# A change to a kernel

A Trainium2 kernel in raw Bass. Each change is traced through the code before it is run; then its result is given, and at the end why.

## The inputs

From the reference program:

~~~python
kernel_name = 'mk_adj_ffn_d4_adj_r2_65ee2d'
~~~

The reference program's inputs, by name, type and shape:

~~~text
x: float32 [16, 512, 128]
adj: float32 [512, 512]
L0_gnn_Wg0: float32 [128, 128]
L0_gnn_bg0: float32 [128]
L0_gnn_Wg1: float32 [128, 128]
L0_gnn_bg1: float32 [128]
L0_gnn_Wih: float32 [4, 512, 128]
L0_gnn_Whh: float32 [4, 512, 128]
L0_gnn_bih: float32 [4, 512]
L0_gnn_bhh: float32 [4, 512]
L0_ffn_Wg: float32 [8, 128]
L0_ffn_bg: float32 [8]
L0_ffn_W1: float32 [8, 512, 128]
L0_ffn_b1: float32 [8, 512]
L0_ffn_W2: float32 [8, 128, 512]
L0_ffn_b2: float32 [8, 128]
L1_gnn_alpha_train: float32 [512]
L1_gnn_w: float32 [128, 128]
L1_gnn_d: float32 [128]
L1_gnn_fc_in_w: float32 [128, 128]
L1_gnn_fc_in_b: float32 [128]
L1_ffn_Wr: float32 [128, 8]
L1_ffn_br: float32 [8]
L1_ffn_W1: float32 [8, 128, 256]
L1_ffn_b1: float32 [8, 256]
L1_ffn_W2: float32 [8, 256, 128]
L1_ffn_b2: float32 [8, 128]
L1_ffn_gamma: float32 [128]
L1_ffn_beta: float32 [128]
L2_gnn_W1: float32 [128, 128]
L2_gnn_b1: float32 [128]
L2_gnn_W2: float32 [128, 128]
L2_gnn_b2: float32 [128]
L2_ffn_Wg: float32 [128, 8]
L2_ffn_bg: float32 [8]
L2_ffn_bias: float32 [8]
L2_ffn_W1: float32 [8, 128, 256]
L2_ffn_b1: float32 [8, 256]
L2_ffn_W2: float32 [8, 256, 128]
L2_ffn_b2: float32 [8, 128]
L3_gnn_W_lin: float32 [128, 128]
L3_gnn_W_val: float32 [128, 128]
L3_gnn_a: float32 [4, 32]
L3_gnn_W_out: float32 [128, 128]
L3_gnn_src: int32 [256]
L3_gnn_dst: int32 [256]
L3_ffn_gamma: float32 [128]
L3_ffn_beta: float32 [128]
L3_ffn_Wr: float32 [128, 8]
L3_ffn_br: float32 [8]
L3_ffn_W1: float32 [8, 128, 256]
L3_ffn_b1: float32 [8, 256]
L3_ffn_W2: float32 [8, 256, 128]
L3_ffn_b2: float32 [8, 128]
~~~

## The kernel

This version passes the check below. Parts that the changes do not touch are left out, as marked.

~~~python
import math
from contextlib import ExitStack
import concourse.bass as bass
import numpy as np
from concourse import mybir
F32 = mybir.dt.float32
BF16 = mybir.dt.bfloat16
ALU = mybir.AluOpType
ACT = mybir.ActivationFunctionType
AX = mybir.AxisListType
P = 128
N = 512
NB = N // P
ds = bass.ds
# ... lines 15 to 30 left out
class Count:
    def __init__(self):
        self.n = 0
    def next(self):
        self.n += 1
        return self.n
    def restart(self):
        self.n = 0
def constants(nc, sb, C):
    C.ident = sb("ident", [P, P])
    C.ones = sb("ones", [P, P])
    C.zero = sb("zero", [P, 1])
    C.lneps = sb("lneps", [P, 1])
# ... lines 44 to 55 left out
def tridiagonalize(nc, C, adj_d, adjT_d, V, G, ER, DR, also):
# ... lines 57 to 59 left out
    with ExitStack() as ctx:
        def sb(name, shape, dt=F32):
            return ctx.enter_context(nc.sbuf_tensor("h_" + name, shape, dt))
        signal = ctx.enter_context(Signals(nc))
        def sem(name):
            return signal("h_" + name)
        A = sb("A", [P, NB, EDGE])
        AT = sb("AT", [P, NB, N])
# ... lines 68 to 101 left out
        ax = ctx.enter_context(nc.psum_tensor("h_ax", [P, NB, 3], F32))
# ... lines 103 to 105 left out
        loaded, made, ch, also_in = sem("loaded"), sem("masks_made"), sem("chain"), sem("also_in")
        root_in, root_out = sem("root_in"), sem("root_out")
        diag_in, row_out, row_sb = sem("diag_in"), sem("row_out"), sem("row_sb")
        ax_out = sem("ax_out")
        part_in, tot_out, dots_out = sem("part_in"), sem("tot_out"), sem("dots_out")
        sums_in, sr_out = sem("sums_in"), sem("sr_out")
        masks_in, scaled_in, scaled_out, kept = sem("masks_in"), sem("scaled_in"), sem("scaled_out"), sem("kept")
# ... lines 113 to 460 left out
def eigenvectors(nc, C, G, ER, DR, V, U, UT, begin):
    NS = 15
    ROUNDS = 4
    CH = 16
    W = NB * NS
    LEAF = 16
    HALF = N // 2
    CHUNKS = HALF // CH
    GRID = 4.0 / (P * W + 1)
    JS = 32
    with ExitStack() as zctx:
# ... lines 472 to 474 left out
        def sem(name):
            return signal("e_" + name)
        made, ch, root_in, root_out = sem("made"), sem("chain"), sem("root_in"), sem("root_out")
        D, E2, ES, t1, pos = keep("D", [P, N]), keep("E2", [P, N]), keep("ES", [P, N]), keep("t1", [P, N]), keep("pos", [P, N])
# ... lines 479 to 483 left out
            def sb(name, shape, dt=F32):
                return fctx.enter_context(nc.sbuf_tensor("e_" + name, shape, dt))
            rad, t2, jrow = sb("rad0", [P, N]), sb("t20", [P, N]), sb("jrow", [P, N])
            stepi = sb("stepi", [P, NB, NS])
            X, u, CNT = sb("X", [P, W]), sb("u", [P, 2, W]), sb("CNT", [P, W])
# ... lines 489 to 786 left out
        with ExitStack() as ctx:
            def sb(name, shape, dt=F32):
                return ctx.enter_context(nc.sbuf_tensor("e_" + name, shape, dt))
# ... lines 790 to 934 left out
            with ExitStack() as sctx:
# ... lines 936 to 938 left out
                ar, va, vb, tt, a2, mh, mx, k1, k2, x1, host, st = [s3(f"w{i}", N // LEAF // 2) for i in range(12)]
                bb, be = s3("bb", N // LEAF // 2), s3("be", N // LEAF // 2)
# ... lines 941 to 1071 left out
        with ExitStack() as ctx:
            def sb(name, shape, dt=F32):
                return ctx.enter_context(nc.sbuf_tensor("q_" + name, shape, dt))
            signal = ctx.enter_context(Signals(nc))
            def sem(name):
                return signal("q_" + name)
            PT = ctx.enter_context(nc.psum_tensor("q_PT", [P, NB, N], F32))
            PG = ctx.enter_context(nc.psum_tensor("q_PG", [P, 4, N], F32))
# ... lines 1080 to 1181 left out
B, S, D, T = 16, 512, 128, 64
# ... lines 1183 to 1186 left out
def load(nc, C, pairs, name="x"):
    with Signals(nc) as signal:
        done = signal(name + "_weights_in")
# ... lines 1190 to 1196 left out
def statistics(nc, C, signal, src, mean, rstd, name, pairs=()):
    with ExitStack() as ctx:
        st = ctx.enter_context(nc.sbuf_tensor(name + "_ln_st", [P, T, 6], F32))
# ... lines 1200 to 1203 left out
        ch, var_in, sd_out = signal(name + "_ln_chain"), signal(name + "_ln_var"), signal(name + "_ln_sd_out")
# ... lines 1205 to 1257 left out
def normalize(nc, dve, ch, done, dst, X, mean, rstd, tile0, n):
    for k in range(n):
        ins = nc.vector.tensor_scalar(dst[:, k, :], X[:, ds(tile0 + k, 1), :].rearrange("p o d -> p (o d)"),
                                      mean[:, ds(tile0 + k, 1)], rstd[:, ds(tile0 + k, 1)], ALU.subtract, ALU.mult)
    return ins
def top2(nc, dve, ch, done, LG, RI, n, rows, W, want_exp):
    V_ = nc.vector
# ... lines 1265 to 1305 left out
class Dense:
# ... lines 1307 to 1309 left out
        self.nc, self.X, self.hs, self.spill = nc, X, hs, spill
        self.slots = B * E * (F // P)
        self.FC = F // P
        def sb(nm, shape, dt=F32):
            return stack.enter_context(nc.sbuf_tensor(f"{name}_{nm}", shape, dt))
        signal = stack.enter_context(Signals(nc))
        def sem(nm):
            return signal(f"{name}_{nm}")
        self.W1, self.W2 = sb("W1", [P, E, F]), sb("W2", [P, E * F // P, D])
        self.b1, self.CB = sb("b1", [P, E * F // P]), sb("CB", [P, T, E])
        self.rows = sb("rows", [P, 2, S])
# ... lines 1321 to 1325 left out
    def front(self, C, w, name):
        nc, X, CB, spill = self.nc, self.X, self.CB, self.spill
        with ExitStack() as ctx:
            def sb(nm, shape, dt=F32):
                return ctx.enter_context(nc.sbuf_tensor(f"{name}_{nm}", shape, dt))
            signal = ctx.enter_context(Signals(nc))
            def sem(nm):
                return signal(f"{name}_{nm}")
            TB = P // E
            Wr, br, RI = sb("Wr", [P, E]), sb("br", [P, E]), sb("RI", [P, E])
            B2 = sb("B2", [P, TB, D])
            mean, rstd = sb("mean", [P, T]), sb("rstd", [P, T])
            XG, xts = sb("XG", [P, 2, GT, D]), sb("xts", [P, 4, S])
            LG, CT = sb("LG", [P, T, E]), sb("CT", [P, T // TB, P])
            W = {k: sb("r_" + k, [P, T])[:, :] for k in ("m", "d", "r", "w1")}
# ... lines 1341 to 1346 left out
            ch, ri_made = sem("ch"), sem("ri_made")
            xg_full, tp_full, xt_full, lg_full = sem("xg_full"), sem("tp_full"), sem("xt_full"), sem("lg_full")
# ... lines 1349 to 1362 left out
            with nc.Block() as block:
# ... lines 1364 to 1371 left out
                def _(dve):
# ... lines 1373 to 1387 left out
                    for k in range(B):
                        dve.wait_ge(b2_out, k + 1)
                        xs = X[:, k * GT:(k + 1) * GT, :].rearrange("p a b -> p (a b)")
# ... lines 1391 to 1405 left out
                def _(pe):
                    for g in range(B + 1):
# ... lines 1408 to 1414 left out
                        if g > 0:
                            pe.wait_ge(xt_full, g)
                            for k in range(GT):
                                at = ((g - 1) * GT + k) * E
# ... lines 1419 to 1426 left out
                    for k in range(B):
                        if k >= 2:
                            pe.wait_ge(b2_added, k - 1)
                        at = k % (TB // GT) * GT
# ... lines 1431 to 1459 left out
    def relu(self, act, s):
        s -= self.FROM_UP
        if 0 <= s < self.slots:
            unit, j = divmod(s, self.FC)
            col = unit % E * self.FC + j
            act.wait_ge(self.h_full, s + 1)
            self.nc.scalar.activation(self.hs[unit % 2][:, j, :], self.hp[s % 3][:, :], ACT.Relu,
                                      bias=self.b1[:, col:col + 1]).then_inc(self.hs_full, 1)
# ... lines 1468 to 1476 left out
def all_experts(nc, C, signal, X, XT, W1, W2, b1, b2, CB, name, F, func):
    NU, UC = E * F // 256, 2
    GT = 4
    with ExitStack() as bctx:
        def sb(nm, shape, dt=F32):
            return bctx.enter_context(nc.sbuf_tensor(f"{name}_{nm}", shape, dt))
        def sem(nm):
            return signal(f"{name}_{nm}")
# ... lines 1485 to 1493 left out
        ch2, warm = sem("ch2"), sem("warm")
        with nc.Block() as block:
            @block.tensor
            def _(pe):
                pe.sem_inc(y_free, 2)
                with pe.Fori(0, B) as g:
                    rows_t = XT[:, ds(g, 1), :].rearrange("p o s -> p (o s)")
                    def up(u):
                        for c in range(UC):
                            col = (u * UC + c) * P
# ... lines 1504 to 1533 left out
            def _(act):
                nc.scalar.activation(CT[:, 0:1], b2[:, 0:1], func).then_inc(warm, 1)
                act.wait_ge(warm, 1)
                with act.Fori(0, B) as g:
                    for u in range(NU):
                        for c in range(UC):
                            act.wait_ge(h_full, 1)
                            act.sem_inc(h_full, -1)
                            nc.scalar.activation(hs[:, u % 2, c, :], hp[:, u % 2, c, :], func,
                                                 bias=b1[:, u * UC + c:u * UC + c + 1]).then_inc(hs_full, 1)
# ... lines 1544 to 1548 left out
            def _(dve):
                V_ = nc.vector
                with dve.Fori(0, B) as g:
# ... lines 1552 to 1570 left out
                    xs = X[:, ds(g * GT, GT), :].rearrange("p a b -> p (a b)")
# ... lines 1572 to 1575 left out
def chosen_experts(nc, C, signal, X, XT, XG, mean, rstd, w, b2, CBT, BS, index, share, YB, name, F, func):
    GT, FC, BUF = 4, F // P, 3
    with ExitStack() as bctx:
        def sb(nm, shape, dt=F32):
            return bctx.enter_context(nc.sbuf_tensor(f"{name}_{nm}", shape, dt))
        def sem(nm):
            return signal(f"{name}_{nm}")
# ... lines 1583 to 1591 left out
        ch2, warm = sem("ch2"), sem("warm")
# ... lines 1593 to 1651 left out
def experts(nc, C, X, w, name, F, func, by_batch=False, affine=False, post=False):
    GT = 4
    with ExitStack() as ctx:
        def sb(nm, shape, dt=F32):
            return ctx.enter_context(nc.sbuf_tensor(f"{name}_{nm}", shape, dt))
        signal = ctx.enter_context(Signals(nc))
        def sem(nm):
            return signal(f"{name}_{nm}")
        if not by_batch:
            W1 = sb("W1", [P, E, F])
            W2 = sb("W2", [P, E * F // P, D])
        b1 = sb("b1", [P, E * F // P])
# ... lines 1664 to 1669 left out
        mean, rstd = sb("mean", [P, T]), sb("rstd", [P, T])
        XG = sb("XG", [P, 2, GT, D])
        xts = sb("xts", [P, 2, S])
        CB = sb("CB", [P, T, E])
        if by_batch:
            FC = F // P
# ... lines 1676 to 1688 left out
        with ExitStack() as actx:
# ... lines 1690 to 1692 left out
            xg_full, xg_free = [sem(f"xg_full{b}") for b in range(2)], [sem(f"xg_free{b}") for b in range(2)]
            tp_full, xt_full = [sem(f"tp_full{b}") for b in range(2)], [sem(f"xt_full{b}") for b in range(2)]
            ch, lg_full = sem("ch"), sem("lg_full")
            with nc.Block() as block:
                @block.vector
                def _(dve):
                    V_ = nc.vector
                    with dve.Fori(0, B // 2) as i:
                        done = Count()
                        for b in range(2):
# ... lines 1703 to 1705 left out
                            if affine:
                                ins.then_inc(ch, 1)
                                dve.wait_ge(ch, done.next())
                                V_.tensor_tensor(XG[:, b], XG[:, b], gm[:, :].unsqueeze(1).broadcast_to([P, GT, D]), ALU.mult).then_inc(ch, 1)
                                dve.wait_ge(ch, done.next())
                                ins = V_.tensor_tensor(XG[:, b], XG[:, b], bt[:, :].unsqueeze(1).broadcast_to([P, GT, D]), ALU.add)
                            ins.then_inc(xg_full[b], 1)
# ... lines 1713 to 1720 left out
                def _(pe):
                    for b in range(2):
                        pe.sem_inc(xg_free[b], 1)
                    with pe.Fori(0, B // 2) as i:
                        for b in range(2):
                            pe.wait_ge(xg_full[b], 1)
                            pe.sem_inc(xg_full[b], -1)
                            for k in range(GT):
                                ins = nc.tensor.transpose(tp[:, b, k * P:(k + 1) * P], XG[:, b, k, :], C.ident[:, :])
                            ins.then_inc(tp_full[b], 1)
                        if not by_batch:
                            for b in range(2):
                                pe.wait_ge(xt_full[b], 1)
                                pe.sem_inc(xt_full[b], -1)
                                for k in range(GT):
                                    ins = nc.tensor.matmul(lp[:, ds((i * 2 + b) * GT * E + k * E, E)], xts[:, b, k * P:(k + 1) * P],
# ... lines 1737 to 1739 left out
                def _(act):
                    with act.Fori(0, B // 2) as i:
                        for b in range(2):
                            act.wait_ge(tp_full[b], 1)
                            act.sem_inc(tp_full[b], -1)
                            ins = nc.scalar.copy(XT[:, ds(i * 2 + b, 1), :].rearrange("p o s -> p (o s)"), tp[:, b, :])
# ... lines 1746 to 1748 left out
            with ExitStack() as rctx:
                rows, n = (B, 1) if by_batch else (P, T)
# ... lines 1751 to 1754 left out
                W = {k: t[0:rows, 0:n] for k, t in tiles.items() if k in ("m", "d", "r", "w1")}
                W |= {k: tiles[k][0:rows, 0:n, :] for k in ("o1", "o2", "l2")}
# ... lines 1757 to 1771 left out
                with nc.Block() as block:
# ... lines 1773 to 1790 left out
                    if by_batch:
                        @block.tensor
                        def _(pe):
# ... lines 1794 to 1798 left out
                            nc.tensor.matmul(pb[0:B, 0:E], C.ones[0:B, 0:B], rw[:, 0, :], start=True, stop=True).then_inc(b_out, 1)
                            pe.wait_ge(b_in, 1)
                            pe.sem_clear(b_in)
                            nc.tensor.matmul(pb[:, 0:2 * P], C.ones[0:B, :], bd[:, :, :, :].rearrange("p c a b -> p (c a b)"),
                                             start=True, stop=True).then_inc(b_out, 1)
                            nc.tensor.transpose(pc8[0:E, 0:B], cbb[:, 0, :], C.ident[0:B, 0:B]).then_inc(b_out, 1)
                    @block.vector
                    def _(dve):
                        V_ = nc.vector
                        done = Count()
# ... lines 1809 to 1813 left out
                        if not by_batch:
                            brb = br[:, :].unsqueeze(1).broadcast_to([P, T, E])
                            V_.tensor_tensor(LG[:, :, :], LG[:, :, :], brb, ALU.add).then_inc(ch, 1)
                            dve.wait_ge(ch, done.next())
                            if "br2" in w:
                                V_.tensor_tensor(LG[:, :, :], LG[:, :, :],
                                                      br2[:, :].unsqueeze(1).broadcast_to([P, T, E]), ALU.add).then_inc(ch, 1)
                                dve.wait_ge(ch, done.next())
                            top2(nc, dve, ch, done, LG[:, :, :], RI, T, P, W, want_exp)
                        else:
                            CAP = float(-(-(B * S * 5) // (4 * E)))
                            def softmax(dst, x):
# ... lines 1826 to 1834 left out
                                V_.tensor_scalar(dst, ex[:, 0, :], c1[:, 2:3], None, ALU.mult).then_inc(ch, 1)
# ... lines 1836 to 1838 left out
                            V_.tensor_scalar(XM[:, :], XM[:, :], 1.0 / S, None, ALU.mult).then_inc(ch, 1)
# ... lines 1840 to 1849 left out
                            V_.tensor_scalar(lb[:, 0, :], pb[0:B, 0:E], float(S), None, ALU.mult).then_inc(ch, 1)
# ... lines 1851 to 1861 left out
                            for c, o in enumerate(("o1", "o2")):
                                V_.tensor_tensor(bd[:, c], bdm[:, :, :], W[o].broadcast_to([B, B, E]), ALU.mult).then_inc(ch, 1)
# ... lines 1864 to 1874 left out
                            for c in range(2):
                                V_.tensor_tensor(pickb[:, c, :, 0:E].rearrange("p b e -> p b e"), chosen[:, c],
                                                 RI[:, :].unsqueeze(1).broadcast_to([P, B, E]), ALU.mult).then_inc(ch, 1)
# ... lines 1878 to 1882 left out
                            for c in range(2):
                                for f in range(FC):
                                    V_.tensor_tensor(pickb[:, c, :, f * E:(f + 1) * E], chosen[:, c],
                                                     b1[:, f::FC].unsqueeze(1).broadcast_to([P, B, E]), ALU.mult).then_inc(ch, 1)
# ... lines 1887 to 1890 left out
                        done.restart()
        if by_batch:
            chosen_experts(nc, C, signal, X, XT, XG, mean, rstd, w, b2, CBT, BS, index, share, YB, name, F, func)
        else:
            all_experts(nc, C, signal, X, XT, W1, W2, b1, b2, CB, name, F, func)
        if post:
            statistics(nc, C, signal, YB, mean, rstd, name + "_post")
            with ExitStack() as pctx:
                ch3 = sem("ch3")
                with nc.Block() as block:
                    @block.vector
                    def _(dve):
                        V_ = nc.vector
                        with dve.Fori(0, B // 4) as i:
                            done = Count()
                            for b in range(4):
                                g, xg = i * 4 + b, XG[:, b % 2]
                                if b >= 2:
                                    dve.wait_ge(ch3, added[b - 2])
                                normalize(nc, dve, ch3, done, xg, YB, mean, rstd, g * GT, GT).then_inc(ch3, 1)
                                dve.wait_ge(ch3, done.next())
                                V_.tensor_tensor(xg, xg, gm[:, :].unsqueeze(1).broadcast_to([P, GT, D]), ALU.mult).then_inc(ch3, 1)
                                dve.wait_ge(ch3, done.next())
                                V_.tensor_tensor(xg, xg, bt[:, :].unsqueeze(1).broadcast_to([P, GT, D]), ALU.add).then_inc(ch3, 1)
                                dve.wait_ge(ch3, done.next())
                                xs = X[:, ds(g * GT, GT), :].rearrange("p a b -> p (a b)")
                                V_.tensor_tensor(xs, xs, flat(xg), ALU.add).then_inc(ch3, 1)
                                added = {**(added if b else {}), b: done.next()}
                            dve.wait_ge(ch3, done.n)
                            dve.sem_clear(ch3)
GT = 4
def diffusion_lstm(nc, C, X, w, adjT_d, name="g0"):
    with ExitStack() as ctx:
        def sb(nm, shape, dt=F32):
            return ctx.enter_context(nc.sbuf_tensor(f"{name}_{nm}", shape, dt))
        signal = ctx.enter_context(Signals(nc))
        def sem(nm):
            return signal(f"{name}_{nm}")
        AT = sb("AT", [P, NB, N])
        W0, W1 = sb("W0", [P, D]), sb("W1", [P, D])
        b0, b1 = sb("b0", [1, D]), sb("b1", [P, D])
        Wih, Whh = sb("Wih", [P, 4, 4 * D]), sb("Whh", [P, 4, 4 * D])
        bih, bhh = sb("bih", [P, 16]), sb("bhh", [P, 16])
        mean, rstd = sb("mean", [P, T]), sb("rstd", [P, T])
        rsum = sb("rsum", [1, N])
# ... lines 1936 to 2113 stand in the diff
        def sb(nm, shape, dt=F32):
            return ctx.enter_context(nc.sbuf_tensor(f"{name}_{nm}", shape, dt))
        signal = ctx.enter_context(Signals(nc))
        def sem(nm):
            return signal(f"{name}_{nm}")
        L1, L1T, L2T = sb("L1", [P, NB, N]), sb("L1T", [P, NB, N]), sb("L2T", [P, NB, N])
        L3, L3T, L6T = sb("L3", [P, NB, N]), sb("L3T", [P, NB, N]), sb("L6T", [P, NB, N])
        al, wT, wTd, dd = sb("al", [P, NB]), sb("wT", [P, D]), sb("wTd", [P, D]), sb("d", [P, 1])
        fcT, fc, fbC = sb("fcT", [P, D]), sb("fc", [P, D]), sb("fbC", [P, 1])
        a16, a78 = sb("a16", [P, NB]), sb("a78", [P, NB])
        R = sb("R", [P, STEPS + 1, D])
        Gm = sb("Gm", [P, STEPS + 1, D])
        Fr = sb("Fr", [1, STEPS + 1, D])
        yrow = sb("yrow", [1, 3, N])
        KC = sb("KC", [P, NB, D])
        mean, rstd = sb("mean", [P, T]), sb("rstd", [P, T])
        statistics(nc, C, signal, X, mean, rstd, name, [(L1[:, :, :], adj_d), (al[:, :], w["alpha"]), (wT[:, :], w["wT"]), (dd[:, :], w["d"]), (fcT[:, :], w["fcT"]),
                  (fc[:, :], w["fc"]), (fbC[:, :], w["bC"])])
        XG = sb("XG", [P, 2, GT, D])
        YT = sb("YT", [P, 2, 3, N])
        UU, VV = sb("UU", [P, NB, D]), sb("VV", [P, NB, D])
        Q = ctx.enter_context(nc.psum_tensor(f"{name}_Q", [P, NB, N], F32))
        TY = ctx.enter_context(nc.psum_tensor(f"{name}_TY", [P, 3, N], F32))
        PR = ctx.enter_context(nc.psum_tensor(f"{name}_PR", [P, N], F32))
        ch, sg = sem("ch"), sem("sg")
        l1_made, l1t_out, l1t_in, l2t_out, l2t_in, l3t_out, l3t_in, l3_out, l3_in, l6t_out, l6t_in = (sem(k) for k in (
            "l1_made", "l1t_out", "l1t_in", "l2t_out", "l2t_in", "l3t_out", "l3t_in", "l3_out", "l3_in", "l6t_out", "l6t_in"))
        wtd_in, r_out, r_in, fr_out, fr_in = sem("wtd_in"), sem("r_out"), sem("r_in"), sem("fr_out"), sem("fr_in")
        row_out, row_in, frow_out = sem("row_out"), sem("row_in"), sem("frow_out")
        with nc.Block() as block:
# ... lines 2144 to 2152 left out
            def _(dve):
                V_ = nc.vector
                done = Count()
                V_.tensor_copy(R[:, 0, :], C.ident[:, :]).then_inc(ch, 1)
# ... lines 2157 to 2165 left out
                for b in range(NB):
# ... lines 2167 to 2169 left out
                    V_.scalar_tensor_tensor(blk, C.ident[:, :], a78[:, b:b + 1], blk, ALU.mult, ALU.add).then_inc(l1_made, 1)
                dve.wait_ge(r_out, 1)
                V_.tensor_scalar(R[:, 1, :], PR[:, 0:D], 1.0 / STEPS, None, ALU.mult).then_inc(r_in, 1)
                for k, (lo, hi) in enumerate(((2, 3), (3, 5), (5, 9))):
# ... lines 2174 to 2190 left out
                for half, (lo, hi) in enumerate(((1, 5), (5, 9))):
# ... lines 2192 to 2209 left out
            def _(pe):
# ... lines 2211 to 2213 left out
                for m in range(NB):
                    for b in range(NB):
                        ins = nc.tensor.transpose(Q[:, m, b * P:(b + 1) * P], L1[:, b, m * P:(m + 1) * P], C.ident[:, :])
# ... lines 2217 to 2235 left out
                for m in range(NB):
                    for b in range(NB):
                        ins = nc.tensor.transpose(Q[:, m, b * P:(b + 1) * P], L3T[:, b, m * P:(m + 1) * P], C.ident[:, :])
# ... lines 2239 to 2253 left out
                for j, MT in ((1, L3T), (2, L6T)):
                    if j == 2:
                        pe.wait_ge(l6t_in, NB)
                    for b in range(NB):
                        ins = nc.tensor.matmul(TY[0:1, j, :], C.ones[:, 0:1], MT[:, b, :], start=(b == 0), stop=(b == NB - 1))
# ... lines 2259 to 2261 left out
        with nc.Block() as block:
            @block.vector
            def _(dve):
                V_ = nc.vector
                done = Count()
                dve.sem_clear(ch)
                normalize(nc, dve, ch, done, XG[:, 0], X, mean, rstd, 0, GT).then_inc(x_full, 1)
                for turn, g in enumerate(range(-1, B)):
                    dve.wait_ge(q_out, turn + 1)
                    V_.tensor_copy(UU[:, :, :], Q[:, :, 2 * D:3 * D]).then_inc(u_in, 1)
                    if g + 2 < B:
                        normalize(nc, dve, ch, done, XG[:, (g + 2) % 2], X, mean, rstd, (g + 2) * GT, GT).then_inc(x_full, 1)
                    xs = X[:, max(g, 0) * GT:(max(g, 0) + 1) * GT, :]
                    if g >= 0:
                        dve.wait_ge(h_free, 1)
                        V_.tensor_tensor(xs, xs, KC[:, :, :], ALU.add).then_inc(ch, 1)
# ... lines 2278 to 2281 left out
                    if g >= 0:
                        dve.wait_ge(ch, done.n)
                        V_.tensor_tensor(xs, xs, Q[:, :, 0:D], ALU.add).then_inc(h_free, 1)
# ... lines 2285 to 2293 left out
            def _(pe):
                for turn, g in enumerate(range(-1, B)):
# ... lines 2296 to 2305 left out
                    if g + 1 < B:
                        pe.wait_ge(x_full, g + 2)
                        for n in range(NB):
                            ins = nc.tensor.transpose(TY[:, 0, n * P:(n + 1) * P], XG[:, (g + 1) % 2, n, :], C.ident[:, :])
                        ins.then_inc(ty_out, 1)
                    def apply(of, col):
                        for n in range(NB):
                            for m in range(NB):
                                ins = nc.tensor.matmul(Q[:, n, col * D:(col + 1) * D], L1T[:, m, n * P:(n + 1) * P], of[:, m, :], start=False,
# ... lines 2315 to 2327 left out
def spectral(nc, C, X, w, name="g2"):
    with ExitStack() as ctx:
        def sb(nm, shape, dt=F32):
            return ctx.enter_context(nc.sbuf_tensor(f"{name}_{nm}", shape, dt))
        signal = ctx.enter_context(Signals(nc))
        def sem(nm):
            return signal(f"{name}_{nm}")
        U, UT = C.U, C.UT
        W1, W2, b1, b2 = sb("W1", [P, D]), sb("W2", [P, D]), sb("b1", [P, 1]), sb("b2", [P, D])
        mean, rstd = sb("mean", [P, T]), sb("rstd", [P, T])
        statistics(nc, C, signal, X, mean, rstd, name, [(W1[:, :], w["W1"]), (W2[:, :], w["W2"]), (b1[:, :], w["b1"]), (b2[:, :], w["b2"].partition_broadcast(P))])
        GB = 4
        XG = sb("XG", [P, GB * GT, D])
        AG, HT = sb("AG", [P, 2, S]), sb("HT", [P, 2, S])
        O = sb("O", [P, GT, GB, D])
        PA = ctx.enter_context(nc.psum_tensor(f"{name}_PA", [P, 2, S], F32))
# ... lines 2344 to 2346 left out
        ch = sem("ch")
        x_full, ag_made, ag_full, h_made, h_full, o_made, o_full = (sem(k) for k in ("x_full", "ag_made", "ag_full", "h_made", "h_full", "o_made", "o_full"))
        y_made, y_free, warm, po_free = sem("y_made"), sem("y_free"), sem("warm"), sem("po_free")
        with nc.Block() as block:
            @block.vector
            def _(dve):
                V_ = nc.vector
                with dve.Fori(0, B // GB) as g:
                    done = Count()
                    normalize(nc, dve, ch, done, XG, X, mean, rstd, g * GB * GT, GB * GT).then_inc(ch, 1)
                    dve.wait_ge(ch, done.next())
                    dve.sem_inc(x_full, 1)
                    for b in range(GB):
                        dve.wait_ge(o_made, 1)
                        dve.sem_inc(o_made, -1)
                        V_.tensor_tensor(O[:, :, b, :], PO[:, b % 2, :, :], b2[:, :].unsqueeze(1).broadcast_to([P, GT, D]), ALU.add).then_inc(ch, 1)
# ... lines 2363 to 2365 left out
                    xs = X[:, ds(g * GB * GT, GB * GT), :].rearrange("p (b n) d -> p n b d", n=GT)
                    for n in range(NB):
                        dve.wait_ge(y_made, 1)
                        dve.sem_inc(y_made, -1)
                        V_.tensor_tensor(xs[:, n, :, :], xs[:, n, :, :], PY[:, n % 2, :, :], ALU.add).then_inc(ch, 1)
# ... lines 2371 to 2419 left out
def attention(nc, C, X, w, adj_d, name="g3"):
    NE, EB, HD, HW = 256, 2, 4, 32
    BH = B * HD
    with ExitStack() as ctx:
        def sb(nm, shape, dt=F32):
            return ctx.enter_context(nc.sbuf_tensor(f"{name}_{nm}", shape, dt))
        signal = ctx.enter_context(Signals(nc))
        def sem(nm):
            return signal(f"{name}_{nm}")
# ... lines 2429 to 2433 left out
        mean, rstd = sb("mean", [P, T]), sb("rstd", [P, T])
# ... lines 2435 to 2447 left out
        ch, made, pe_ok, ln_ok = sem("ch"), sem("made"), sem("pe_ok"), sem("ln_ok")
        XG = sb("XG", [P, 2, GT, D])
# ... lines 2450 to 2526 left out
        with ExitStack() as pctx:
# ... lines 2528 to 2531 left out
            xg_full, g_made, g_full, l_made, l_full, s_made, v_made, lx_full = (
                sem(k) for k in ("xg_full", "g_made", "g_full", "l_made", "l_full", "s_made", "v_made", "lx_full"))
# ... lines 2534 to 2662 left out
        with ExitStack() as pctx:
# ... lines 2664 to 2666 left out
            with nc.Block() as block:
                @block.vector
                def _(dve):
                    V_ = nc.vector
                    with dve.Fori(0, B // 2) as i:
# ... lines 2672 to 2678 left out
                        for b in range(2):
                            dve.wait_ge(po_made, 1)
                            dve.sem_inc(po_made, -1)
                            xs = X[:, ds((i * 2 + b) * GT, GT), :].rearrange("p a b -> p (a b)")
# ... lines 2683 to 2708 left out
def program(nc, d, out):
# ... lines 2710 to 2712 left out
    with ExitStack() as ctx:
        def sb(name, shape, dt=F32):
            return ctx.enter_context(nc.sbuf_tensor(name, shape, dt))
        constants(nc, sb, C)
        C.U, C.UT = sb("U", [P, NB, N]), sb("UT", [P, NB, N])
        X = sb("X", [P, T, D])
        with ExitStack() as ectx:
            V, G, ER, DR = (ectx.enter_context(nc.sbuf_tensor("t_" + k, s, F32)) for k, s in
# ... lines 2721 to 2741 left out
def expert_arrays(W1, b1, W2, b2):
    e, d, f = W1.shape
    return dict(W1=np.ascontiguousarray(W1.transpose(1, 0, 2)),
                W2=np.ascontiguousarray(W2.reshape(e * f // 128, 128, d).transpose(1, 0, 2)),
                b1=np.ascontiguousarray(b1.reshape(e * f // 128, 128).T), b2=np.ascontiguousarray(b2))
# ... lines 2747 to 2788 left out
~~~

## The check

Each version is built for the chip and then run in the instruction-level simulator with its race detector on. The run must end, and the outputs must be finite and agree with the reference within bounds. A version can fail by a data race, a semaphore race, a deadlock, NaN or inf, wrong values, a read of memory that it has not written, or a refusal by the build. The simulator fills memory that was never written with NaN and refuses most reads of bytes that still belong to an earlier tile.

## Change 1, to the kernel above

~~~diff
--- before.py
+++ after.py
@@ -1936,178 +1936,185 @@
         statistics(nc, C, signal, X, mean, rstd, name, [(AT[:, :, :], adjT_d), (W0[:, :], w["W0"]), (W1[:, :], w["W1"]),
                   (b0[:, :], w["b0"].partition_broadcast(1)), (b1[:, :], w["b1"].partition_broadcast(P)),
                   (Wih[:, :, :], w["Wih"]), (Whh[:, :, :], w["Whh"]), (bih[:, :], w["bih"]), (bhh[:, :], w["bhh"])])
-        XG = sb("XG", [P, 2 * GT, D])
-        G, H1, Y1 = sb("G", [P, 2, S]), sb("H1", [P, 2, S]), sb("Y1", [P, 2, S])
-        HL = sb("HL", [P, 2, S])
-        HH, CC = sb("HH", [P, S]), sb("CC", [P, S])
-        gt, tc, ig = sb("gt", [P, 4, S]), sb("tc", [P, S]), sb("ig", [P, S])
-        PAB = ctx.enter_context(nc.psum_tensor(f"{name}_PAB", [P, 4, S], F32))
-        PA, PB = PAB[:, 0:2, :], PAB[:, 2:4, :]
-        PG = ctx.enter_context(nc.psum_tensor(f"{name}_PG", [P, 4, S], F32))
+        XG = [sb(f"XG{st}", [P, 2 * GT, D]) for st in range(2)]
+        G, H1, Y1, HL = ([sb(f"{k}{st}", [P, 2, S]) for st in range(2)] for k in ("G", "H1", "Y1", "HL"))
+        HH, CC, tc, ig = ([sb(f"{k}{st}", [P, S]) for st in range(2)] for k in ("HH", "CC", "tc", "ig"))
+        gt = [sb(f"gt{st}", [P, 4, S]) for st in range(2)]
+        PG = [ctx.enter_context(nc.psum_tensor(f"{name}_PG{st}", [P, 4, S], F32)) for st in range(2)]
         ch = sem("ch")
         with nc.Block() as block:
             @block.tensor
             def _(pe):
                 for s in range(NB):
-                    ins = nc.tensor.matmul(PA[0:1, 0, :], C.ones[:, 0:1], AT[:, s, :], start=(s == 0), stop=(s == NB - 1))
+                    ins = nc.tensor.matmul(PG[0][0:1, 0, :], C.ones[:, 0:1], AT[:, s, :], start=(s == 0), stop=(s == NB - 1))
                 ins.then_inc(ch, 1)
             @block.vector
             def _(dve):
                 dve.wait_ge(ch, 1)
                 dve.sem_clear(ch)
                 done = Count()
-                nc.vector.tensor_copy(rsum[:, :], PA[0:1, 0, :]).then_inc(ch, 1)
+                nc.vector.tensor_copy(rsum[:, :], PG[0][0:1, 0, :]).then_inc(ch, 1)
                 dve.wait_ge(ch, done.next())
                 nc.vector.tensor_tensor(bih[:, :], bih[:, :], bhh[:, :], ALU.add).then_inc(ch, 1)
                 dve.wait_ge(ch, done.next())
                 dve.sem_clear(ch)
                 done.restart()
-        xg_full, ax_full, g_full = sem("xg_full"), sem("ax_full"), sem("g_full")
-        h1_made, h1_full, y_made, y1_full = sem("h1_made"), sem("h1_full"), sem("y_made"), sem("y1_full")
-        h2_made, hl_full = sem("h2_made"), sem("hl_full")
-        gates_made, gates_full, cell_full, tanh_full, hid_full = (sem("gates_made"), sem("gates_full"), sem("cell_full"),
-                                                                  sem("tanh_full"), sem("hid_full"))
-        out_made, x_done, warm = sem("out_made"), sem("x_done"), sem("warm")
+        xg_full, ax_out, g_in = sem("xg_full"), sem("ax_out"), sem("g_in")
+        h1_out, h1_in, y_out, y1_in = sem("h1_out"), sem("h1_in"), sem("y_out"), sem("y1_in")
+        h2_out, hl_in = sem("h2_out"), sem("hl_in")
+        gates_out, gates_in, cell_in, tanh_in, hid_in = (sem("gates_out"), sem("gates_in"), sem("cell_in"),
+                                                         sem("tanh_in"), sem("hid_in"))
+        out_out, x_added, warm = sem("out_out"), sem("x_added"), sem("warm")
         SIG, TANH = ACT.Sigmoid, ACT.Tanh
-        banks = (PG, PAB)
         steps = [(1, 0, S, bb) for bb in range(2)]
         steps += [(p, t, 2 * (S // p), None) for p in (2, 3, 4) for t in range(p)]
-        def windows(p, t, bb):
+        stages = ["ax", "h1", "y", "h2"] + steps + ["out"]
+        order = [(2 * i + st, st, stage) for i in range(B // 4) for stage in stages for st in range(2)]
+        gate_order = lambda t: (0, 2, 3) if t == 0 else (1, 0, 2, 3)
+        gates_at, turn_at, read_at, n_gates, n_turns, n_read = {}, {}, {}, 0, 0, 0
+        for pair, st, stage in order:
+            if stage in steps:
+                gates_at[pair, stage], turn_at[pair, stage] = n_gates, n_turns
+                n_gates, n_turns = n_gates + len(gate_order(stage[1])), n_turns + 1
+                n_read += len(gate_order(stage[1])) - 1
+                read_at[pair, stage] = n_read
+        def windows(st, p, t, bb):
             if bb is not None:
-                return HL[:, bb, :]
+                return HL[st][:, bb, :]
             nw = S // p
-            return HL[:, :, t:t + p * (nw - 1) + 1:p]
+            return HL[st][:, :, t:t + p * (nw - 1) + 1:p]
         with nc.Block() as block:
             @block.vector
             def _(dve):
                 V_ = nc.vector
-                with dve.Fori(0, B // 2) as i:
-                    done = Count()
-                    normalize(nc, dve, ch, done, XG, X, mean, rstd, i * 2 * GT, 2 * GT).then_inc(xg_full, 1)
-                    for bb in range(2):
-                        dve.wait_ge(y_made, 1)
-                        dve.sem_inc(y_made, -1)
-                        V_.tensor_tensor(Y1[:, bb, :].rearrange("p (a b) -> p a b", b=D),
-                                         PA[:, bb, :].rearrange("p (a b) -> p a b", b=D),
-                                         b1[:, :].unsqueeze(1).broadcast_to([P, NB, D]), ALU.add).then_inc(y1_full, 1)
-                    for p, t, n, bb in steps:
+                done, gated = Count(), Count()
+                def rows(pair):
+                    normalize(nc, dve, ch, done, XG[pair % 2], X, mean, rstd, pair * 2 * GT, 2 * GT).then_inc(xg_full, 1)
+                rows(0)
+                rows(1)
+                for pair, st, stage in order:
+                    if stage == "y":
+                        for bb in range(2):
+                            dve.wait_ge(y_out, 2 * pair + bb + 1)
+                            V_.tensor_tensor(Y1[st][:, bb, :].rearrange("p (a b) -> p a b", b=D),
+                                             PG[st][:, bb, :].rearrange("p (a b) -> p a b", b=D),
+                                             b1[:, :].unsqueeze(1).broadcast_to([P, NB, D]), ALU.add).then_inc(y1_in, 1)
+                        if pair + 2 < B // 2:
+                            rows(pair + 2)
+                    elif stage == "out":
+                        for bb in range(2):
+                            dve.wait_ge(out_out, 2 * pair + bb + 1)
+                            at = (2 * pair + bb) * GT
+                            xs = X[:, at:at + GT, :].rearrange("p a b -> p (a b)")
+                            V_.tensor_tensor(xs, xs, PG[st][:, 2 + bb, :], ALU.add).then_inc(x_added, 1)
+                    elif stage in steps:
+                        p, t, n, bb = stage
+                        cc, g, c_new = CC[st][:, 0:n], gt[st], tc[st][:, 0:n]
                         if t:
-                            dve.wait_ge(gates_full, 1)
-                            dve.sem_inc(gates_full, -1)
-                            V_.tensor_tensor(CC[:, 0:n], CC[:, 0:n], gt[:, 1, 0:n], ALU.mult).then_inc(ch, 1)
-                            dve.wait_ge(ch, done.next())
-                        dve.wait_ge(gates_full, 1)
-                        dve.sem_inc(gates_full, -1)
+                            dve.wait_ge(gates_in, gated.next())
+                            V_.tensor_tensor(cc, cc, g[:, 1, 0:n], ALU.mult).then_inc(ch, 1)
+                            kept = done.next()
+                        dve.wait_ge(gates_in, gated.next())
                         if t:
-                            V_.tensor_tensor(ig[:, 0:n], gt[:, 0, 0:n], gt[:, 2, 0:n], ALU.mult).then_inc(ch, 1)
-                            dve.wait_ge(ch, done.next())
-                            V_.tensor_tensor(CC[:, 0:n], CC[:, 0:n], ig[:, 0:n], ALU.add).then_inc(cell_full, 1)
+                            V_.tensor_tensor(ig[st][:, 0:n], g[:, 0, 0:n], g[:, 2, 0:n], ALU.mult).then_inc(ch, 1)
+                            dve.wait_ge(ch, kept)
+                            dve.wait_ge(ch, done.next())
+                            V_.tensor_tensor(cc, cc, ig[st][:, 0:n], ALU.add).then_inc(cell_in, 1)
                         else:
-                            V_.tensor_tensor(CC[:, 0:n], gt[:, 0, 0:n], gt[:, 2, 0:n], ALU.mult).then_inc(cell_full, 1)
-                        dve.wait_ge(tanh_full, 1)
-                        dve.sem_inc(tanh_full, -1)
-                        dst, o, c = HH[:, 0:n], gt[:, 3, 0:n], tc[:, 0:n]
+                            V_.tensor_tensor(cc, g[:, 0, 0:n], g[:, 2, 0:n], ALU.mult).then_inc(cell_in, 1)
+                        dve.wait_ge(tanh_in, turn_at[pair, stage] + 1)
+                        dst, o = HH[st][:, 0:n], g[:, 3, 0:n]
                         if t == p - 1:
-                            dst = windows(p, p - 1, bb)
+                            dst = windows(st, p, p - 1, bb)
                             if bb is None:
-                                o, c = (a.rearrange("p (b n) -> p b n", b=2) for a in (o, c))
-                        V_.tensor_tensor(dst, o, c, ALU.mult).then_inc(hid_full, 1)
-                    for h in range(2):
-                        dve.wait_ge(out_made, 1)
-                        dve.sem_inc(out_made, -1)
-                        xs = X[:, ds(i * 2 * GT + h * GT, GT), :].rearrange("p a b -> p (a b)")
-                        V_.tensor_tensor(xs, xs, PA[:, h, :], ALU.add).then_inc(ch, 1)
-                        dve.wait_ge(ch, done.next())
-                    dve.sem_clear(ch)
-                    done.restart()
-                    dve.sem_inc(x_done, 1)
+                                o, c_new = (a.rearrange("p (b n) -> p b n", b=2) for a in (o, c_new))
+                        V_.tensor_tensor(dst, o, c_new, ALU.mult).then_inc(hid_in, 1)
+                        gated.next()
+                dve.wait_ge(x_added, B)
+                dve.sem_clear(ch)
             @block.tensor
             def _(pe):
-                pe.sem_inc(x_done, 1)
-                with pe.Fori(0, B // 2) as i:
-                    pe.wait_ge(xg_full, 1)
-                    pe.sem_inc(xg_full, -1)
-                    pe.wait_ge(x_done, 1)
-                    pe.sem_inc(x_done, -1)
-                    for bb in range(2):
-                        for s in range(NB):
-                            ins = nc.tensor.matmul(PA[:, bb, :], XG[:, bb * GT + s, :], AT[:, s, :], start=(s == 0), stop=(s == NB - 1))
-                        ins.then_inc(ax_full, 1)
-                    for bb in range(2):
-                        pe.wait_ge(g_full, 1)
-                        pe.sem_inc(g_full, -1)
-                        nc.tensor.matmul(PB[:, bb, :], W0[:, :], G[:, bb, :], start=True, stop=False)
-                        nc.tensor.matmul(PB[:, bb, :], b0[:, :], rsum[:, :], start=False, stop=True).then_inc(h1_made, 1)
-                    for bb in range(2):
-                        pe.wait_ge(h1_full, 1)
-                        pe.sem_inc(h1_full, -1)
-                        for s in range(NB):
-                            ins = nc.tensor.matmul(PA[:, bb, s * P:(s + 1) * P], H1[:, bb, s * P:(s + 1) * P], W1[:, :], start=True, stop=True)
-                        ins.then_inc(y_made, 1)
-                    for bb in range(2):
-                        pe.wait_ge(y1_full, 1)
-                        pe.sem_inc(y1_full, -1)
-                        for s in range(NB):
-                            ins = nc.tensor.matmul(PB[:, bb, :], Y1[:, bb, s * P:(s + 1) * P], AT[:, s, :], start=(s == 0), stop=(s == NB - 1))
-                        ins.then_inc(h2_made, 1)
-                    def input_part(p, t, n, bb):
-                        x = windows(p, t, bb)
-                        for gi in (0, 2, 3) if t == 0 else (1, 0, 2, 3):
-                            out = banks[t % 2][:, gi, 0:n]
+                before = {}
+                for pair, st, stage in order:
+                    bank = PG[st]
+                    if stage == "ax":
+                        pe.wait_ge(xg_full, pair + 1)
+                        for bb in range(2):
+                            for s in range(NB):
+                                ins = nc.tensor.matmul(bank[:, bb, :], XG[st][:, bb * GT + s, :], AT[:, s, :], start=(s == 0), stop=(s == NB - 1))
+                            ins.then_inc(ax_out, 1)
+                    elif stage == "h1":
+                        if pair >= 2:
+                            pe.wait_ge(x_added, 2 * (pair - 1))
+                        for bb in range(2):
+                            pe.wait_ge(g_in, 2 * pair + bb + 1)
+                            nc.tensor.matmul(bank[:, 2 + bb, :], W0[:, :], G[st][:, bb, :], start=True, stop=False)
+                            nc.tensor.matmul(bank[:, 2 + bb, :], b0[:, :], rsum[:, :], start=False, stop=True).then_inc(h1_out, 1)
+                    elif stage == "y":
+                        for bb in range(2):
+                            pe.wait_ge(h1_in, 2 * pair + bb + 1)
+                            for s in range(NB):
+                                ins = nc.tensor.matmul(bank[:, bb, s * P:(s + 1) * P], H1[st][:, bb, s * P:(s + 1) * P], W1[:, :], start=True, stop=True)
+                            ins.then_inc(y_out, 1)
+                    elif stage == "h2":
+                        for bb in range(2):
+                            pe.wait_ge(y1_in, 2 * pair + bb + 1)
+                            for s in range(NB):
+                                ins = nc.tensor.matmul(bank[:, 2 + bb, :], Y1[st][:, bb, s * P:(s + 1) * P], AT[:, s, :], start=(s == 0), stop=(s == NB - 1))
+                            ins.then_inc(h2_out, 1)
+                    elif stage == "out":
+                        pe.wait_ge(hid_in, before[st] + 1)
+                        for bb in range(2):
+                            for s in range(NB):
+                                ins = nc.tensor.transpose(bank[:, 2 + bb, s * P:(s + 1) * P], HL[st][:, bb, s * P:(s + 1) * P], C.ident[:, :])
+                            ins.then_inc(out_out, 1)
+                    else:
+                        p, t, n, bb = stage
+                        if stage == steps[0]:
+                            pe.wait_ge(hl_in, 2 * pair + 2)
+                        elif t == 0:
+                            pe.wait_ge(hid_in, before[st] + 1)
+                        if t:
+                            pe.wait_ge(gates_in, read_at[pair, (p, t - 1, n, bb)])
+                        x = windows(st, p, t, bb)
+                        for gi in gate_order(t):
+                            out = bank[:, gi, 0:n]
                             o2 = out if bb is not None else out.rearrange("p (b n) -> p b n", b=2)
                             ins = nc.tensor.matmul(o2, Wih[:, p - 1, gi * D:(gi + 1) * D], x, start=True, stop=(t == 0))
                             if t == 0:
-                                ins.then_inc(gates_made, 1)
-                    for p, t, n, bb in steps:
-                        if (p, t) == (1, 0):
-                            pe.wait_ge(hl_full, 1)
-                            pe.sem_inc(hl_full, -1)
-                        if (p, bb) != (1, 0):
-                            pe.wait_ge(hid_full, 1)
-                            pe.sem_inc(hid_full, -1)
-                        if t == 0:
-                            input_part(p, t, n, bb)
-                        else:
-                            for gi in (1, 0, 2, 3):
-                                nc.tensor.matmul(banks[t % 2][:, gi, 0:n], Whh[:, p - 1, gi * D:(gi + 1) * D], HH[:, 0:n],
-                                                 start=False, stop=True).then_inc(gates_made, 1)
-                        if t + 1 < p:
-                            input_part(p, t + 1, n, bb)
-                    pe.wait_ge(hid_full, 1)
-                    pe.sem_inc(hid_full, -1)
-                    for h in range(2):
-                        for s in range(NB):
-                            ins = nc.tensor.transpose(PA[:, h, s * P:(s + 1) * P], HL[:, h, s * P:(s + 1) * P], C.ident[:, :])
-                        ins.then_inc(out_made, 1)
+                                ins.then_inc(gates_out, 1)
+                        if t:
+                            pe.wait_ge(hid_in, before[st] + 1)
+                            for gi in gate_order(t):
+                                nc.tensor.matmul(bank[:, gi, 0:n], Whh[:, p - 1, gi * D:(gi + 1) * D], HH[st][:, 0:n],
+                                                 start=False, stop=True).then_inc(gates_out, 1)
+                        before[st] = turn_at[pair, stage]
             @block.scalar
             def _(act):
-                nc.scalar.activation(tc[:, 0:1], bih[:, 0:1], SIG).then_inc(warm, 1)
+                nc.scalar.activation(tc[0][:, 0:1], bih[:, 0:1], SIG).then_inc(warm, 1)
                 act.wait_ge(warm, 1)
-                with act.Fori(0, B // 2) as i:
+                for pair, st, stage in order:
+                    bank = PG[st]
                     for bb in range(2):
-                        act.wait_ge(ax_full, 1)
-                        act.sem_inc(ax_full, -1)
-                        nc.scalar.activation(G[:, bb, :], PA[:, bb, :], ACT.Copy).then_inc(g_full, 1)
-                    for bb in range(2):
-                        act.wait_ge(h1_made, 1)
-                        act.sem_inc(h1_made, -1)
-                        nc.scalar.activation(H1[:, bb, :], PB[:, bb, :], ACT.Relu).then_inc(h1_full, 1)
-                    for bb in range(2):
-                        act.wait_ge(h2_made, 1)
-                        act.sem_inc(h2_made, -1)
-                        nc.scalar.activation(HL[:, bb, :], PB[:, bb, :], ACT.Relu).then_inc(hl_full, 1)
-                    for p, t, n, bb in steps:
-                        gates = (0, 2, 3) if t == 0 else (1, 0, 2, 3)
-                        for gi in gates:
-                            act.wait_ge(gates_made, 1)
-                            act.sem_inc(gates_made, -1)
+                        if stage == "ax":
+                            act.wait_ge(ax_out, 2 * pair + bb + 1)
+                            nc.scalar.activation(G[st][:, bb, :], bank[:, bb, :], ACT.Copy).then_inc(g_in, 1)
+                        elif stage == "h1":
+                            act.wait_ge(h1_out, 2 * pair + bb + 1)
+                            nc.scalar.activation(H1[st][:, bb, :], bank[:, 2 + bb, :], ACT.Relu).then_inc(h1_in, 1)
+                        elif stage == "h2":
+                            act.wait_ge(h2_out, 2 * pair + bb + 1)
+                            nc.scalar.activation(HL[st][:, bb, :], bank[:, 2 + bb, :], ACT.Relu).then_inc(hl_in, 1)
+                    if stage in steps:
+                        p, t, n, bb = stage
+                        for k, gi in enumerate(gate_order(t)):
+                            act.wait_ge(gates_out, gates_at[pair, stage] + k + 1)
                             col = (p - 1) * 4 + gi
-                            ins = nc.scalar.activation(gt[:, gi, 0:n], banks[t % 2][:, gi, 0:n], TANH if gi == 2 else SIG, bias=bih[:, col:col + 1])
-                            if gi in (1, 2):
-                                ins.then_inc(gates_full, 1)
-                        act.wait_ge(cell_full, 1)
-                        act.sem_inc(cell_full, -1)
-                        nc.scalar.activation(tc[:, 0:n], CC[:, 0:n], TANH).then_inc(tanh_full, 1)
+                            ins = nc.scalar.activation(gt[st][:, gi, 0:n], bank[:, gi, 0:n], TANH if gi == 2 else SIG, bias=bih[:, col:col + 1])
+                            if gi != 0:
+                                ins.then_inc(gates_in, 1)
+                        act.wait_ge(cell_in, turn_at[pair, stage] + 1)
+                        nc.scalar.activation(tc[st][:, 0:n], CC[st][:, 0:n], TANH).then_inc(tanh_in, 1)
 def ode(nc, C, X, w, adj_d, name="g1"):
     STEPS, STRIDE = 8, 3
     with ExitStack() as ctx:
~~~

### Trace

1. The hunk by hunk list.
 - Buffers: `XG`, `G`, `H1`, `Y1`, `HL`, `HH`, `CC`, `tc`, `ig`, `gt` become lists of two, one per stream `st`. `PAB` goes, and `PG` becomes two [P, 4, 512] fp32 tensors.
 - Row-sum block: the output moves from `PA` to `PG[0][0:1, 0, :]`.
 - Semaphores: 17 before and 17 after, all but `xg_full` and `warm` under new names. The Python tables `order`, `gates_at`, `turn_at`, `read_at` are added.
 - Vector, tensor and scalar programs: `Fori` over pairs is unrolled, with pairs 2i and 2i+1 interleaved stage by stage. Decremented semaphores become absolute counts. `x_added` replaces `x_done`.

2. Space. Per stream, in bytes per partition: `XG` 4096, four of 4096, four of 2048, `gt` 8192, so 36864. Two streams take 73728. `AT`, `Wih`, `Whh`, `X`, `U`, `UT`, the small weights, `mean`, `rstd` and `rsum` add about 79 KB, giving about 153 KB of visible tensors. The Trainium skill's SBUF page gives about 208 KiB usable. PSUM: 4 + 4 banks is exactly the 8 that `PAB` and `PG` held. Names such as `g0_H10` and `g0_G1` do not collide with `W0`, `b0` or `b1`.

3. Tables. Steps are (1,0,512,0), (1,0,512,1), then p=2 (n=512), p=3 (n=340), p=4 (n=256): 11 turns. Gates per pair: 3+3+7+11+15 = 39, of which 28 have `gi != 0`. `order` gives pairs 0,1 for each stage, then 2,3, up to 6,7. All three engines walk the same `order`. Final values: `gates_out` 312, `gates_in` 224, `hid_in` 88.

4. Do the vector engine's `gated` counts agree with the scalar engine's increments? At t=0 the gates run 0,2,3 with increments at 2 and 3. `gated.next()` waits for gate 2, and the closing `gated.next()` absorbs gate 3. At t>0 the order is 1,0,2,3 with increments at 1,2,3. The first wait is gate 1, the second gate 2, the closing one gate 3. `read_at` adds `len - 1`, namely 2 or 3. First values: pair 0 step 0 gives 2, pair 1 step 0 gives 4. The counts agree. Gate 0 has no increment, but it is issued ahead of gate 2 on a strict FIFO queue, so gate 2's increment covers it.

5. Early-stage counts. `ax_out`: pair 0 gives 1,2, pair 1 gives 3,4, pair 7 gives 15,16, and the waits are `2 * pair + bb + 1`. `g_in`, `h1_out`, `h1_in`, `y_out`, `y1_in` and `h2_out` use the same formula. `hl_in` is awaited at `2 * pair + 2`, after both halves. Each semaphore has one incrementing engine, and its increments come in pair order, so a value has one meaning.

6. Can `rows(pair + 2)` overwrite `XG[st]` while the tensor engine reads it? It follows `dve.wait_ge(y_out, 2 * pair + bb + 1)` for bb=1. The y matmuls come after that pair's ax matmuls, and matmuls complete in program order. For pair 0 the wait is 2, then `rows(2)` brings `xg_full` to 3, which the ax stage of pair 2 awaits. Pairs 6 and 7 load nothing. Closed.

7. Banks 0 and 1 of one `PG[st]`. The y matmuls overwrite ax results that the scalar engine copies to `G`. h1 waited `g_in` for both halves before y. steps[0] overwrites bank 0 after h2 waited `y1_in` for both halves. The ax stage of pair 2 overwrites gate banks 0 and 1 after the preceding `out` waited `hid_in`, whose hidden product waited tanh, queued behind all gate reads. Closed.

8. Banks 2 and 3. h2 overwrites h1 after y waited `h1_in`. steps[0] overwrites h2 after `hl_in`. `out` overwrites gates 2 and 3 after `hid_in`. Does h1 of pair 2 overwrite `out` before the add to `X`? `pe.wait_ge(x_added, 2 * (pair - 1))` gives 2 for pair 2, both halves of pair 0; pair 7 waits for 12, through pair 5. Closed.

9. Recurrent gate banks. The old code alternated `banks[t % 2]`; now t and t-1 share a bank. Before the input matmuls at t=1 of p=2, pair 0: `pe.wait_ge(gates_in, read_at[pair, (p, t - 1, n, bb)])`. Turns so far: 2,4,6,8 after both p=1 steps on both streams, then 10 for pair 0's p=2, t=0. Value 10 is its gate 3 increment, after which all its reads from the bank are complete. The input matmul has `start=True`, the `Whh` one `start=False`, and each gate has a whole bank, so no other group clears its written bits. Only `Whh` increments `gates_out` at t>0, so the scalar engine never reads a half sum.

10. `hid_in` on two streams. `before[st]` is that stream's preceding global turn. Pair 0's p=1 turns are 0 and 2, pair 1's are 1 and 3. Pair 0's second step waits for 1, pair 1's second for 2. Pair 0's p=2, t=0 (turn 4) waits for 3. Last: pair 7's `out` waits for 88. The vector engine increments `hid_in` once per turn in the same order, so the counts match.

11. Reuse of `gt`, `tc`, `CC`, `ig`, `HH`. The scalar engine rewrites `gt[st]` after `gates_out` of the next turn, which the tensor engine raises only after `hid_in` of the preceding turn (for steps[0], after the previous pair's `out`). That product is the last reader of `gt` and `tc`. `CC` is rewritten after the vector engine's own `tanh_in` wait. `ig` is read by the add that raises `cell_in`, which precedes that tanh. `HH` is rewritten after tanh of a turn whose gates consumed its `Whh` matmuls. Closed.

12. Same-engine dependencies on the vector engine at t>0. The keep product raises `ch` (`kept`), the `ig` product raises it again, and both are waited before the sum. `ch` starts at 0, cleared in the row-sum block, and reaches 96. `normalize` does not touch it. The final `sem_clear(ch)` follows every wait on it. Closed.

13. `HL`. At t<p-1 the product writes `HH`; only t=p-1 writes the last window. The early input read at t>0 therefore needs only the preceding p's write, awaited at t=0. For p=3 the last window ends at index 509. `h2` of pair 2 rewrites `HL[0]` after `h2_out`, behind pair 0's `out` transposes. Closed.

14. Cycle? The tensor engine at (stream 0, t=1) needs the scalar engine past stream 0's t=0 gates, whose matmuls are issued earlier. The scalar engine stops at `cell_in`, which needs only its own earlier increments. The tensor engine issues stream 1's t=0 without waiting for stream 0's present turn. h1 of pair 2 needs `out` of pair 0, earlier in every program. No cycle closes.

15. Semaphores now end nonzero. `Signals` is left out. The printed old code already left `x_done` at 1 and `warm` at 1, so a nonzero end is not new. Operand legality: every vector instruction has at most one PSUM input, and all operands start at partition 0.

16. No fault was found. The riskiest new access is the same-bank input matmul at t>0, ordered by the `read_at` wait of step 9. What remains is the unseen `Signals` body and allocations not printed. The forecast is a pass.

Verdict before the run: it passes the check (chance of passing: 90 in 100).

### Result

The version passed the check. It also gave the right result on a Trainium2 chip.

## Why change 1 passed

A near version failed with a data race:

~~~text
PsumBankConflict: PSUM bank conflict (core 0): PE WRITE(g0_PG0) and the earlier Activation READ(g0_PG0) both use PSUM bank 0, partitions 0-31, and nothing orders them: the earlier instruction is Activation instruction #3308 and engine PE is only synchronized with Activation instructions through #3307.
Prior Instruction I-51090 : ACT Activation wait:S[g0_gates_out]>=13 out=[dt.float32@g0_gt0_set:[[2048, 128], [1, 512]]] in=[dt.float32@g0_PG0_set:[[2048, 128], [1, 512]], dt.float32@g0_bih_set+4:[[16, 128], [1, 1]], 1, 0] func=ActivationFunctionType.Sigmoid 
[cut]
~~~

From that version to this one:

~~~diff
--- before.py
+++ after.py
@@ -1972,9 +1972,11 @@
         order = [(2 * i + st, st, stage) for i in range(B // 4) for stage in stages for st in range(2)]
         gate_order = lambda t: (0, 2, 3) if t == 0 else (1, 0, 2, 3)
-        gates_at, turn_at, n_gates, n_turns = {}, {}, 0, 0
+        gates_at, turn_at, read_at, n_gates, n_turns, n_read = {}, {}, {}, 0, 0, 0
         for pair, st, stage in order:
             if stage in steps:
                 gates_at[pair, stage], turn_at[pair, stage] = n_gates, n_turns
                 n_gates, n_turns = n_gates + len(gate_order(stage[1])), n_turns + 1
+                n_read += len(gate_order(stage[1])) - 1
+                read_at[pair, stage] = n_read
         def windows(st, p, t, bb):
             if bb is not None:
@@ -2028,4 +2030,5 @@
                                 o, c_new = (a.rearrange("p (b n) -> p b n", b=2) for a in (o, c_new))
                         V_.tensor_tensor(dst, o, c_new, ALU.mult).then_inc(hid_in, 1)
+                        gated.next()
                 dve.wait_ge(x_added, B)
                 dve.sem_clear(ch)
@@ -2072,4 +2075,6 @@
                         elif t == 0:
                             pe.wait_ge(hid_in, before[st] + 1)
+                        if t:
+                            pe.wait_ge(gates_in, read_at[pair, (p, t - 1, n, bb)])
                         x = windows(st, p, t, bb)
                         for gi in gate_order(t):
@@ -2107,5 +2112,5 @@
                             col = (p - 1) * 4 + gi
                             ins = nc.scalar.activation(gt[st][:, gi, 0:n], bank[:, gi, 0:n], TANH if gi == 2 else SIG, bias=bih[:, col:col + 1])
-                            if gi in (1, 2):
+                            if gi != 0:
                                 ins.then_inc(gates_in, 1)
                         act.wait_ge(cell_in, turn_at[pair, stage] + 1)
~~~

The riskiest point is that both time steps of a stream now share `PG[st]`, where the old code alternated `banks[t % 2]`. The input matmuls for t+1 are issued before the `hid_in` wait, so something else must hold them until the scalar engine has read step t's gates.

The line that does so is `pe.wait_ge(gates_in, read_at[pair, (p, t - 1, n, bb)])`. For pair 0, p=2, t=1 the value is 10: four p=1 turns at two increments each, plus two. The tenth is gate 3's, the last read, on a FIFO scalar queue.

The near version lacked that wait. Its message names the Activation read with `g0_gates_out>=13`: `gates_at` is 12, so this is gate 0 of pair 0's p=2, t=0. The write is likely the t=1 input matmul of gate 0. #3307 is likely turn 3's tanh, reached through pair 1's `hid_in` wait of 4.

`if gi != 0` makes the last read visible, and the added `gated.next()` keeps the vector engine's count in step. The message states the rule, a shared bank and partitions with nothing ordering them; the Trainium skill's PSUM page says such a collision is an unarbitrated hardware error.

The trace in hindsight. The forecast was right. Step 9 decided it, with 10 at the first t=1, and steps 3 and 4 supplied counts that recount correctly: 224 `gates_in`, 312 `gates_out`, 88 `hid_in`.

Step 14 has two false phrases. `cell_in` "needs only its own earlier increments": the vector program also passes `y_out` and, from pair 2 on, `out_out` waits raised by the tensor engine, all earlier in `order`. "earlier in every program": the scalar program has no "out" branch; only tensor and vector do. The conclusion of no cycle stands, and the run ended.

Step 2's total covers visible tensors and step 15 rested on the unseen `Signals`; the pass settles both for this build. The chip run separately gave the right result.

To carry over. When double-buffered PSUM banks are merged so that early matmuls reuse the bank just read, check that the writer waits for a count that includes the reader's last read, and that every other waiter on that semaphore is recounted.
